# A change to a kernel

A Trainium2 kernel in Tile for eight cores. Each change is traced through the code before it is run; then its result is given, and at the end why.

## The inputs

From the reference program:

~~~python
kernel_name = 'mk_flamingo_gated_d1_seqx_r4_0173ec'
~~~

The reference program's inputs, by name, type and shape, before any split over the cores:

~~~text
x: bfloat16 [4, 512, 256]
ctx_1024: bfloat16 [4, 512, 256]
g_xattn: bfloat16 [1]
g_ffn: bfloat16 [1]
L0_xattn_Wq: bfloat16 [256, 256]
L0_xattn_bq: bfloat16 [256]
L0_xattn_Wk: bfloat16 [256, 256]
L0_xattn_bk: bfloat16 [256]
L0_xattn_Wv: bfloat16 [256, 256]
L0_xattn_bv: bfloat16 [256]
L0_xattn_Wo: bfloat16 [256, 256]
L0_xattn_bo: bfloat16 [256]
L0_ffn_w_router: bfloat16 [256, 8]
L0_ffn_fc1_w: bfloat16 [8, 256, 512]
L0_ffn_fc2_w: bfloat16 [8, 256, 256]
L0_ffn_gate_w: bfloat16 [256, 512]
L0_ffn_up_w: bfloat16 [256, 512]
L0_ffn_down_w: bfloat16 [512, 256]
~~~

## The kernel

This version passes the check below.

~~~python
from contextlib import ExitStack
from concourse import mybir
from concourse.masks import make_identity
import concourse.bass as bass
AF = mybir.ActivationFunctionType
ALU = mybir.AluOpType
AX = mybir.AxisListType
ET = mybir.EngineType
BF = mybir.dt.bfloat16
F32 = mybir.dt.float32
F32R = mybir.dt.float32r
SAFE = 280.0
def input_shard_spec():
    return {
        "x": (("core_a", "core_b"), "hbm", None),
        "ctx_1024": (("core_a", "core_b"), None, None),
    }
def kernel(tc, ins, outs):
    nc = tc.nc
    out = outs[0]
    with (
        tc.sbuf_pool(name="const", bufs=1) as cst,
        tc.sbuf_pool(name="work", bufs=2) as wk,
        tc.sbuf_pool(name="pp", bufs=8) as ppool,
        tc.psum_pool(name="ps_m", bufs=2) as ps_m,
        tc.psum_pool(name="ps_o", bufs=1) as ps_o,
        tc.psum_pool(name="ps_y", bufs=1) as ps_y,
        ExitStack() as late,
    ):
        early = ExitStack()
        ps_s = early.enter_context(tc.psum_pool(name="ps_s", bufs=2))
        x_sb = cst.tile([128, 2, 256], BF, name="x_sb")
        c_sb = cst.tile([128, 4, 256], BF, name="c_sb")
        w_sb = {n: cst.tile([128, 2, 256], BF, name=n) for n in ("Wk", "Wq", "Wv", "Wo")}
        def wload(eng, n):
            eng.dma_start(out=w_sb[n][:], in_=ins["L0_xattn_" + n][:, :].rearrange("(t p) d -> p t d", p=128))
        def wload_half(eng, n, t):
            eng.dma_start(out=w_sb[n][:, t, :], in_=ins["L0_xattn_" + n][t * 128:(t + 1) * 128, :])
        xv = ins["x"][0].rearrange("(t p) d -> t p d", p=128)
        cv = ins["ctx_1024"][0].rearrange("(t p) d -> p t d", p=128)
        rows = cst.tile([1, 4, 256], BF, name="rows")
        def row_load(i, n):
            nc.sync.dma_start(out=rows[:, i, :], in_=ins["L0_xattn_" + n][None, :])
        nc.sync.dma_start(out=x_sb[:, 0, :], in_=xv[0])
        wload_half(nc.scalar, "Wk", 0)
        nc.sync.dma_start(out=c_sb[:, 0:2, :], in_=cv[:, 0:2])
        wload_half(nc.scalar, "Wq", 0)
        nc.scalar.preload_act_table(AF.Exp)
        nc.sync.dma_start(out=c_sb[:, 2:4, :], in_=cv[:, 2:4])
        row_load(0, "bq")
        wload_half(nc.sync, "Wk", 1)
        wload_half(nc.sync, "Wq", 1)
        wload(nc.sync, "Wv")
        nc.sync.dma_start(out=x_sb[:, 1, :], in_=xv[1])
        row_load(1, "bv")
        row_load(2, "bo")
        grow = cst.tile([1, 2], BF, name="grow")
        nc.sync.dma_start(out=grow[:, 0:1], in_=ins["g_xattn"][None, :])
        nc.sync.dma_start(out=grow[:, 1:2], in_=ins["g_ffn"][None, :])
        wload(nc.sync, "Wo")
        wr = cst.tile([128, 2, 8], BF, name="wr")
        nc.sync.dma_start(out=wr[:], in_=ins["L0_ffn_w_router"][:, :].rearrange("(t p) e -> p t e", p=128))
        gate = cst.tile([128, 2, 512], BF, name="gate")
        up = cst.tile([128, 2, 512], BF, name="up")
        down = cst.tile([128, 4, 256], BF, name="down")
        fc1 = cst.tile([128, 8, 2, 512], BF, name="fc1")
        fc2 = cst.tile([128, 8, 2, 256], BF, name="fc2")
        nc.sync.dma_start(out=gate[:], in_=ins["L0_ffn_gate_w"][:, :].rearrange("(t p) e -> p t e", p=128))
        nc.sync.dma_start(out=up[:], in_=ins["L0_ffn_up_w"][:, :].rearrange("(t p) e -> p t e", p=128))
        nc.sync.dma_start(out=down[:], in_=ins["L0_ffn_down_w"][:, :].rearrange("(t p) e -> p t e", p=128))
        for e in range(0, 8, 2):
            nc.sync.dma_start(out=fc1[:, e:e + 2], in_=ins["L0_ffn_fc1_w"][e:e + 2].rearrange("e (t p) f -> p e t f", p=128))
            nc.sync.dma_start(out=fc2[:, e:e + 2], in_=ins["L0_ffn_fc2_w"][e:e + 2].rearrange("e (t p) f -> p e t f", p=128))
        warm = cst.tile([128, 512], BF, name="warm")
        nc.vector.memset(warm[:], 0.0)
        ident = cst.tile([128, 128], BF, name="ident")
        make_identity(nc, ident[:])
        mhalf = cst.tile([128, 1], F32, name="mhalf")
        nc.vector.memset(mhalf[:], -0.5)
        ones = cst.tile([1, 128], BF, name="ones")
        nc.vector.memset(ones[:], 1.0)
        c256 = cst.tile([128, 128], BF, name="c256")
        nc.vector.memset(c256[:], 1.0 / 256.0)
        vaug = cst.tile([128, 4, 16, 17], BF, name="vaug")
        nc.vector.memset(vaug[:, :, :, 16:17], 1.0)
        vaug2 = cst.tile([128, 4, 2, 2, 8, 17], BF, name="vaug2")
        pw = ps_s.tile([128, 512], F32, name="s")
        for _ in range(6):
            nc.tensor.matmul(pw[:], lhsT=warm[:, 0:128], rhs=warm[:], start=True, stop=True)
        hmask = cst.tile([128, 8], F32, name="hmask")
        nc.vector.tensor_reduce(out=hmask[:], in_=ident[:].rearrange("p (h s) -> p h s", s=16), axis=AX.X, op=ALU.add)
        hfull = cst.tile([128, 8, 128], BF, name="hfull")
        nc.gpsimd.tensor_copy(out=hfull[:], in_=hmask[:].unsqueeze(2).to_broadcast([128, 8, 128]))
        identf = cst.tile([128, 128], F32, name="identf")
        def ln_stats(src, tag):
            st = wk.tile([128, 6], F32, name="st" + tag)
            nc.vector.bn_stats(out=st[:], in_=src)
            return ln_rest(st, tag)
        def ln_rest(st, tag):
            mv = wk.tile([128, 2], F32, name="mv" + tag)
            nc.vector.bn_aggr(out=mv[:], in_=st[:])
            rs = wk.tile([128, 1], F32, name="rs" + tag)
            ve = wk.tile([128, 1], F32, name="ve" + tag)
            nc.vector.tensor_scalar(out=ve[:], in0=mv[:, 1:2], scalar1=1e-5, scalar2=None, op0=ALU.add)
            nc.gpsimd.tensor_tensor(out=rs[:], in0=ve[:], in1=mhalf[:], op=ALU.pow)
            return mv, rs
        def ln_apply(dst, src, mv, rs):
            nc.vector.tensor_scalar(out=dst, in0=src, scalar1=mv[:, 0:1], scalar2=rs[:], op0=ALU.subtract, op1=ALU.mult)
        def transpose_w(pool, tag, dst, src):
            pt = pool.tile([128, 2, 256], BF, name=tag)
            for ib in range(2):
                for ob in range(2):
                    nc.tensor.transpose(pt[:, ib, ob * 128:(ob + 1) * 128], src[:, ob, ib * 128:(ib + 1) * 128], ident[:])
            nc.vector.tensor_copy(out=dst[:], in_=pt[:])
        def transpose_half(pool, tag, dst, src, ob):
            pt = pool.tile([128, 2, 128], BF, name=tag)
            for ib in range(2):
                nc.tensor.transpose(pt[:, ib, :], src[:, ob, ib * 128:(ib + 1) * 128], ident[:])
            nc.vector.tensor_copy(out=dst[:, :, ob * 128:(ob + 1) * 128], in_=pt[:])
        xln = cst.tile([128, 2, 256], BF, name="xln")
        wkT, wqT, wvT = [cst.tile([128, 2, 256], BF, name=n) for n in ("wkT", "wqT", "wvT")]
        woT = cst.tile([128, 2, 256], F32R, name="woT")
        woTb = cst.tile([128, 2, 256], BF, name="woTb")
        ctxT = cst.tile([128, 2, 512], BF, name="ctxT")
        kT = cst.tile([128, 2, 512], BF, name="kT")
        qn = cst.tile([128, 2, 2, 128], BF, name="qn")
        qz = cst.tile([128, 2, 2, 8, 128], BF, name="qz")
        bqc = cst.tile([128, 2], F32, name="bqc")
        cn = cst.tile([128, 2, 2, 8, 16], F32, name="cn")
        def ctx_transpose(hf, pool, tag, copy):
            pt = pool.tile([128, 2, 256], BF, name=tag)
            for ib in range(2):
                for t in range(2):
                    nc.tensor.transpose(pt[:, ib, t * 128:(t + 1) * 128], c_sb[:, 2 * hf + t, ib * 128:(ib + 1) * 128], ident[:])
            copy(out=ctxT[:, :, hf * 256:(hf + 1) * 256], in_=pt[:])
        def xtrans(t, pool, tag):
            xT = wk.tile([128, 2, 128], BF, name="xT")
            pt = pool.tile([128, 2, 128], BF, name=tag)
            for ib in range(2):
                nc.tensor.transpose(pt[:, ib, :], xln[:, t, ib * 128:(ib + 1) * 128], ident[:])
            nc.vector.tensor_copy(out=xT[:], in_=pt[:])
            return xT
        def kproj(b, pool, tag):
            pk = pool.tile([128, 512], F32, name=tag)
            for hf in range(2):
                for ib in range(2):
                    ks = slice(hf * 256, (hf + 1) * 256)
                    nc.tensor.matmul(pk[:, ks], lhsT=wkT[:, ib, b * 128:(b + 1) * 128], rhs=ctxT[:, ib, ks], start=ib == 0, stop=ib == 1)
            return pk
        def qproj(t, b, xT, first=False):
            pq = ps_m.tile([128, 128], F32, name="m")
            for ib in range(2):
                nc.tensor.matmul(pq[:], lhsT=wqT[:, ib, b * 128:(b + 1) * 128], rhs=xT[:, ib, :], start=ib == 0, stop=ib == 1)
            if first:
                nc.vector.scalar_tensor_tensor(
                    out=qz[:, b, t, 0:2, :], in0=pq[:].unsqueeze(1).to_broadcast([128, 2, 128]), scalar=bqc[:, b:b + 1],
                    in1=hfull[:, 0:2, :], op0=ALU.add, op1=ALU.mult)
            nc.vector.tensor_scalar(out=qn[:, b, t, :], in0=pq[:], scalar1=bqc[:, b:b + 1], scalar2=None, op0=ALU.add)
        def qmask(t, b, h, n):
            nc.vector.tensor_tensor(
                out=qz[:, b, t, h:h + n, :], in0=qn[:, b, t:t + 1, :].to_broadcast([128, n, 128]),
                in1=hfull[:, h:h + n, :], op=ALU.mult)
        def vproj(k2):
            pv = ps_m.tile([128, 2, 256], F32, name="m")
            for kk in range(2):
                kb = 2 * k2 + kk
                for ib in range(2):
                    nc.tensor.matmul(pv[:, kk, :], lhsT=ctxT[:, ib, kb * 128:(kb + 1) * 128], rhs=wvT[:, ib, :], start=ib == 0, stop=ib == 1)
            nc.vector.tensor_copy(out=vaug[:, 2 * k2:2 * k2 + 2, :, 0:16], in_=pv[:].rearrange("p k (h s) -> p k h s", s=16))
        class Att:
            def __init__(self, t):
                self.t = t
                self.p = {}
            def scores(self, i):
                b, h = i // 4, (2 * i) % 8
                s = ps_s.tile([128, 4, 256], F32, name="s")
                for kb in range(4):
                    nc.tensor.matmul(
                        s[:, kb, :], lhsT=kT[:, b, kb * 128:(kb + 1) * 128],
                        rhs=qz[:, b, self.t, h:h + 2, :].rearrange("p h q -> p (h q)"), start=True, stop=True)
                p = ppool.tile([128, 4, 2, 128], BF, name="p")
                nc.scalar.activation(out=p[:].rearrange("p k h q -> p (k h q)"), in_=s[:].rearrange("p k q -> p (k q)"), func=AF.Exp, scale=0.25)
                self.p[i] = p
            def pv(self, i):
                if i == 0:
                    self.po = (ps_y if self.t else ps_o).tile([128, 16, 17], F32, name="y" if self.t else "po")
                p = self.p.pop(i)
                for hh in range(2):
                    h = 2 * i + hh
                    for kb in range(4):
                        nc.tensor.matmul(self.po[:, h, :], lhsT=p[:, kb, hh, :], rhs=vaug[:, kb, h, :], start=kb == 0, stop=kb == 3)
            def normalise(self):
                rc = wk.tile([128, 16], F32, name="rc")
                nc.vector.reciprocal(out=rc[:], in_=self.po[:, :, 16])
                nc.vector.tensor_tensor(
                    out=cn[:, :, self.t], in0=self.po[:, :, 0:16].rearrange("p (b h) s -> p b h s", b=2),
                    in1=rc[:].rearrange("p (b h) -> p b h", b=2).unsqueeze(3).to_broadcast([128, 2, 8, 16]), op=ALU.mult)
        def safe_attention():
            cnv = cn[:].rearrange("p b t h s -> p b (t h) s")
            qzv = qz[:].rearrange("p b t h q -> p b (t h) q")
            vv = vaug2[:].rearrange("p k b t h s -> p k b (t h) s")
            for t in range(2):
                nc.vector.tensor_copy(out=vaug2[:, :, :, t], in_=vaug[:].rearrange("p k (b h) s -> p k b h s", b=2))
            for b in range(2):
                with tc.For_i(0, 16) as i:
                    vh = wk.tile([128, 4, 17], BF, name="vh")
                    nc.vector.tensor_copy(out=vh[:], in_=vv[:, :, b, bass.ds(i, 1), :].rearrange("p k a s -> p k (a s)"))
                    s = ps_m.tile([128, 512], F32, name="m")
                    nc.tensor.matmul(s[:], lhsT=qzv[:, b, bass.ds(i, 1), :].rearrange("p a q -> p (a q)"), rhs=kT[:, b, :], start=True, stop=True)
                    nm = wk.tile([128, 1], F32, name="nm")
                    nc.vector.reduce_max(out=nm[:], in_=s[:], axis=AX.X)
                    nc.vector.tensor_scalar(out=nm[:], in0=nm[:], scalar1=-0.25, scalar2=None, op0=ALU.mult)
                    p = wk.tile([128, 512], BF, name="psafe")
                    nc.scalar.activation(out=p[:], in_=s[:], func=AF.Exp, scale=0.25, bias=nm[:])
                    ptp = ps_m.tile([128, 4, 128], BF, name="m")
                    for kb in range(4):
                        nc.tensor.transpose(ptp[:, kb, :], p[:, kb * 128:(kb + 1) * 128], ident[:])
                    pT = wk.tile([128, 4, 128], BF, name="psafeT")
                    nc.vector.tensor_copy(out=pT[:], in_=ptp[:])
                    po = ps_o.tile([128, 17], F32, name="po")
                    for kb in range(4):
                        nc.tensor.matmul(po[:], lhsT=pT[:, kb, :], rhs=vh[:, kb, :], start=kb == 0, stop=kb == 3)
                    rc = wk.tile([128, 1], F32, name="rcs")
                    nc.vector.reciprocal(out=rc[:], in_=po[:, 16:17])
                    nc.vector.tensor_scalar(out=cnv[:, b, bass.ds(i, 1), :].rearrange("p a s -> p (a s)"), in0=po[:, 0:16], scalar1=rc[:], scalar2=None, op0=ALU.mult)
        tg = cst.tile([128, 2], F32, name="tg")
        borow = cst.tile([1, 256], BF, name="borow")
        wrc = cst.tile([128, 2, 8], F32, name="wrc")
        class Post:
            def __init__(self, t):
                self.t = t
                self.x1 = wk.tile([128, 256], F32, name="x1")
                self.x2T = wk.tile([128, 2, 128], BF, name="x2T")
                self.x2s = wk.tile([128, 8, 2, 128], BF, name="x2s")
                self.se = wk.tile([128, 8], BF, name="se")
            def run(self, copy):
                t, x1, x2T = self.t, self.x1, self.x2T
                ptt = ps_m.tile([128, 2, 128], F32, name="m")
                for ib in range(2):
                    nc.tensor.transpose(ptt[:, ib, :], cn[:, ib, t].rearrange("p h s -> p (h s)"), identf[:])
                cT = wk.tile([128, 2, 128], F32R, name="cT")
                nc.vector.tensor_copy(out=cT[:], in_=ptt[:])
                px = ps_m.tile([128, 256], F32, name="m")
                nc.tensor.matmul(px[:], lhsT=ones[:], rhs=borow[:], start=True, stop=False)
                yield
                for ib in range(2):
                    nc.tensor.matmul(px[:], lhsT=cT[:, ib, :], rhs=woT[:, ib, :], start=False, stop=ib == 1)
                nc.vector.scalar_tensor_tensor(out=x1[:], in0=px[:], scalar=tg[:, 0:1], in1=x_sb[:, t, :], op0=ALU.mult, op1=ALU.add)
                mv, rs = ln_stats(x1[:], "b")
                yield
                p1 = ps_m.tile([128, 2, 128], F32, name="m")
                for ib in range(2):
                    nc.tensor.transpose(p1[:, ib, :], x1[:, ib * 128:(ib + 1) * 128], identf[:])
                x1T = wk.tile([128, 2, 128], F32, name="x1T")
                copy(out=x1T[:], in_=p1[:])
                x2 = wk.tile([128, 256], BF, name="x2")
                ln_apply(x2[:], x1[:], mv, rs)
                yield
                pl = ps_m.tile([128, 8], F32, name="m")
                for ib in range(2):
                    nc.tensor.matmul(pl[:], lhsT=x1T[:, ib, :], rhs=wrc[:, ib, :], start=ib == 0, stop=ib == 1)
                mx = wk.tile([128, 8], F32, name="mx")
                nc.vector.max(out=mx[:], in_=pl[:])
                df = wk.tile([128, 1], F32, name="df")
                nc.vector.tensor_scalar(out=df[:], in0=mx[:, 0:1], scalar1=mx[:, 1:2], scalar2=rs[:], op0=ALU.subtract, op1=ALU.mult)
                th = wk.tile([128, 1], F32, name="th")
                nc.scalar.activation(out=th[:], in_=df[:], func=AF.Tanh, scale=0.5)
                m1 = wk.tile([128, 8], F32, name="m1")
                nc.vector.tensor_scalar(out=m1[:], in0=pl[:], scalar1=mx[:, 0:1], scalar2=None, op0=ALU.is_ge)
                c2 = wk.tile([128, 8], F32, name="c2")
                nc.vector.tensor_scalar(out=c2[:], in0=pl[:], scalar1=mx[:, 1:2], scalar2=0.5, op0=ALU.is_ge, op1=ALU.mult)
                dd = wk.tile([128, 8], F32, name="dd")
                nc.vector.tensor_tensor(out=dd[:], in0=m1[:], in1=c2[:], op=ALU.subtract)
                yield
                p2 = ps_m.tile([128, 2, 128], BF, name="m")
                for ib in range(2):
                    nc.tensor.transpose(p2[:, ib, :], x2[:, ib * 128:(ib + 1) * 128], ident[:])
                nc.vector.tensor_copy(out=x2T[:], in_=p2[:])
                nc.vector.scalar_tensor_tensor(out=self.se[:], in0=dd[:], scalar=th[:], in1=c2[:], op0=ALU.mult, op1=ALU.add)
            def spread(self, hf, copy):
                x2T, se = self.x2T, self.se
                sb = wk.tile([128, 4, 128], BF, name="sb")
                pe = ps_o.tile([128, 4, 128], F32, name="po")
                for q in range(4):
                    e = 4 * hf + q
                    nc.tensor.matmul(pe[:, q, :], lhsT=se[:, e:e + 1].to_broadcast([128, 128]), rhs=ident[:], start=True, stop=True)
                copy(out=sb[:], in_=pe[:])
                for q in range(4):
                    e = 4 * hf + q
                    eng = nc.gpsimd if q % 2 else nc.vector
                    eng.tensor_tensor(out=self.x2s[:, e], in0=x2T[:], in1=sb[:, q:q + 1, :].to_broadcast([128, 2, 128]), op=ALU.mult)
        class Ffn:
            def __init__(self, post):
                self.post = post
                self.h = {}
            def unit(self, u):
                self.up(u, ps_f.tile([128, 512], F32, name="f")[:])
                self.silu(u)
            def up(self, u, ph):
                po = self.post
                for m in range(4):
                    for ib in range(2):
                        if u < 2:
                            w = (gate if m < 2 else up)[:, ib, u * 256 + (m % 2) * 128:u * 256 + (m % 2 + 1) * 128]
                            r = po.x2T[:, ib, :]
                        else:
                            w = fc1[:, u - 2, ib, m * 128:(m + 1) * 128]
                            r = po.x2T[:, ib, :] if m < 2 else po.x2s[:, u - 2, ib, :]
                        nc.tensor.matmul(ph[:, m * 128:(m + 1) * 128], lhsT=w, rhs=r, start=ib == 0, stop=ib == 1)
                self.h[u] = ph
            def silu(self, u):
                ph = self.h[u]
                sl = wk.tile([128, 256], BF, name="sl", bufs=3)
                nc.scalar.activation(out=sl[:], in_=ph[:, 0:256], func=AF.Silu)
                self.h[u] = (ph, sl)
            def mul(self, u):
                ph, sl = self.h[u]
                h = wk.tile([128, 2, 128], BF, name="h", bufs=12)
                nc.vector.tensor_tensor(out=h[:].rearrange("p a b -> p (a b)"), in0=ph[:, 256:512], in1=sl[:], op=ALU.mult)
                self.h[u] = h
            def fc2(self, u, c=None):
                if u == 0:
                    w = 256 if c is None else 128
                    self.y = getattr(self, "y", {})
                    self.y[c] = (ps_o if c else ps_y).tile([128, w], F32, name="po" if c else "y")
                h = self.h[u]
                for kb in range(2):
                    w = down[:, 2 * u + kb, :] if u < 2 else fc2[:, u - 2, kb, :]
                    if c is not None:
                        w = w[:, c * 128:(c + 1) * 128]
                    nc.tensor.matmul(self.y[c][:], lhsT=h[:, kb, :], rhs=w, start=u == 0 and kb == 0, stop=u == 9 and kb == 1)
            def finish(self, c=None):
                t = self.post.t
                cs = slice(0, 256) if c is None else slice(c * 128, (c + 1) * 128)
                nc.vector.scalar_tensor_tensor(
                    out=mine[t if c is None else t + c][:], in0=self.y[c][:], scalar=tg[:, 1:2], in1=self.post.x1[:, cs], op0=ALU.mult, op1=ALU.add)
        order = ExitStack()
        order.enter_context(tc.manual_schedule(engines={ET.PE, ET.Activation, ET.DVE, ET.Pool}))
        mvA, rsA = ln_stats(x_sb[:, 0, :], "a")
        nc.gpsimd.tensor_copy(out=identf[:], in_=ident[:])
        transpose_half(ps_m, "m", wkT, w_sb["Wk"], 0)
        ln_apply(xln[:, 0, :], x_sb[:, 0, :], mvA, rsA)
        ctx_transpose(0, ps_y, "y", nc.scalar.copy)
        transpose_half(ps_m, "m", wqT, w_sb["Wq"], 0)
        xT = xtrans(0, ps_o, "po")
        ctx_transpose(1, ps_m, "m", nc.vector.tensor_copy)
        stB = wk.tile([128, 6], F32, name="stB")
        pbq = ps_o.tile([128, 2], F32, name="po")
        for ib in range(2):
            nc.tensor.matmul(pbq[:, ib:ib + 1], lhsT=rows[:, 0, ib * 128:(ib + 1) * 128], rhs=ones[:, 0:1], start=True, stop=True)
        nc.vector.tensor_copy(out=bqc[:], in_=pbq[:])
        pk0 = kproj(0, ps_s, "s")
        nc.scalar.copy(out=kT[:, 0, :], in_=pk0[:])
        qproj(0, 0, xT, first=True)
        transpose_half(ps_y, "y", wkT, w_sb["Wk"], 1)
        qmask(0, 0, 2, 2)
        transpose_half(ps_m, "m", wqT, w_sb["Wq"], 1)
        A, B = Att(0), Att(1)
        A.scores(0)
        A.scores(1)
        pk1 = kproj(1, ps_y, "y")
        qmask(0, 0, 4, 4)
        transpose_w(ps_m, "m", wvT, w_sb["Wv"])
        vproj(0)
        A.scores(2)
        nc.vector.tensor_copy(out=kT[:, 1, :], in_=pk1[:])
        qproj(0, 1, xT)
        qmask(0, 1, 0, 4)
        vproj(1)
        A.scores(3)
        A.pv(0)
        qmask(0, 1, 4, 4)
        nc.vector.bn_stats(out=stB[:], in_=x_sb[:, 1, :])
        mvB, rsB = ln_rest(stB, "a")
        A.scores(4)
        A.pv(1)
        ln_apply(xln[:, 1, :], x_sb[:, 1, :], mvB, rsB)
        A.scores(5)
        xT = xtrans(1, ps_y, "y")
        A.pv(2)
        qm = cst.tile([128, 2], F32, name="qm")
        km = cst.tile([128, 2], F32, name="km")
        nc.vector.tensor_reduce(out=km[:], in_=kT[:], axis=AX.X, op=ALU.max, apply_absolute_value=True)
        A.scores(6)
        A.pv(3)
        qproj(1, 0, xT)
        qproj(1, 1, xT)
        qmask(1, 0, 0, 8)
        A.scores(7)
        A.pv(4)
        qmask(1, 1, 0, 8)
        B.scores(0)
        A.pv(5)
        pb = ps_m.tile([128, 4], F32, name="m")
        for ib in range(2):
            nc.tensor.matmul(pb[:, ib:ib + 1], lhsT=rows[:, 1, ib * 128:(ib + 1) * 128], rhs=ones[:, 0:1], start=True, stop=True)
        nc.tensor.matmul(pb[:, 2:4], lhsT=ones[:], rhs=grow[:], start=True, stop=True)
        bvc = cst.tile([128, 2], BF, name="bvc")
        gc = cst.tile([128, 2], F32, name="gc")
        nc.vector.tensor_copy(out=bvc[:], in_=pb[:, 0:2])
        nc.vector.tensor_copy(out=gc[:], in_=pb[:, 2:4])
        nc.scalar.activation(out=tg[:], in_=gc[:], func=AF.Tanh)
        transpose_w(ps_m, "m", woTb, w_sb["Wo"])
        nc.gpsimd.tensor_copy(out=woT[:], in_=woTb[:])
        B.scores(1)
        A.pv(6)
        A.pv(7)
        A.normalise()
        pbo = ps_m.tile([1, 256], F32, name="m")
        for ib in range(2):
            nc.tensor.matmul(pbo[:], lhsT=bvc[:, ib:ib + 1], rhs=woTb[:, ib, :], start=ib == 0, stop=ib == 1)
        nc.vector.tensor_tensor(out=borow[:], in0=pbo[:], in1=rows[:, 2, :], op=ALU.add)
        pwr = ps_m.tile([128, 8], F32, name="m")
        for ib in range(2):
            nc.tensor.matmul(pwr[:], lhsT=c256[:], rhs=wr[:, ib, :], start=ib == 0, stop=ib == 1)
        for ib in range(2):
            nc.vector.tensor_tensor(out=wrc[:, ib, :], in0=wr[:, ib, :], in1=pwr[:], op=ALU.subtract)
        post = [Post(0), Post(1)]
        ga = post[0].run(nc.vector.tensor_copy)
        B.scores(2)
        B.pv(0)
        next(ga)
        B.scores(3)
        next(ga)
        B.pv(1)
        B.scores(4)
        next(ga)
        B.pv(2)
        B.scores(5)
        next(ga)
        B.pv(3)
        B.scores(6)
        next(ga, None)
        B.pv(4)
        fa, fb = Ffn(post[0]), Ffn(post[1])
        B.scores(7)
        for u in range(2):
            fa.up(u, ps_m.tile([128, 512], F32, name="m")[:])
        B.pv(5)
        post[0].spread(0, nc.vector.tensor_copy)
        B.pv(6)
        early_h = [ps_s.tile([128, 2, 512], F32, name="s")]
        for u in range(2, 4):
            fa.up(u, early_h[0][:, u - 2, :])
        B.pv(7)
        B.normalise()
        gb = post[1].run(nc.scalar.copy)
        early_h.append(ps_s.tile([128, 2, 512], F32, name="s"))
        for u in range(4, 6):
            fa.up(u, early_h[1][:, u - 4, :])
        fa.silu(0)
        fa.silu(1)
        fa.mul(0)
        fa.mul(1)
        next(gb)
        fa.silu(2)
        fa.silu(3)
        fa.fc2(0)
        fa.mul(2)
        next(gb)
        fa.mul(3)
        fa.fc2(1)
        post[0].spread(1, nc.scalar.copy)
        fa.silu(4)
        fa.silu(5)
        early.close()
        ps_f = late.enter_context(tc.psum_pool(name="ps_f", bufs=4, reuse_waits="tile"))
        bm = cst.tile([1, 16], F32, name="bm")
        bms = cst.tile([1, 8, 16], F32, name="bms")
        bx = cst.tile([1, 1], F32, name="bx")
        fl = cst.tile([1, 1], mybir.dt.int32, name="fl")
        qk = cst.tile([128, 2], F32, name="qk")
        def bound(b):
            nc.vector.tensor_reduce(out=qm[:, b:b + 1], in_=qn[:, b].rearrange("p t q -> p (t q)"), axis=AX.X, op=ALU.max, apply_absolute_value=True)
        def bound2():
            nc.vector.tensor_tensor(out=qk[:], in0=qm[:], in1=km[:], op=ALU.mult)
            pf = ps_m.tile([1, 2, 8], F32, name="m")
            for b in range(2):
                nc.tensor.matmul(pf[:, b, :], lhsT=qk[:, b:b + 1], rhs=hmask[:], start=True, stop=True)
            nc.vector.tensor_copy(out=bm[:], in_=pf[:].rearrange("p b h -> p (b h)"))
        def flagged():
            nc.vector.tensor_reduce(out=bx[:], in_=bms[:].rearrange("p r h -> p (r h)"), axis=AX.X, op=ALU.max)
            nc.vector.tensor_scalar(out=fl[:], in0=bx[:], scalar1=SAFE, scalar2=None, op0=ALU.is_ge)
        mine = [cst.tile([128, w], BF, name="mine%d" % i) for i, w in enumerate((256, 128, 128))]
        every = [cst.tile([128, 8, 256], BF, name="every%d" % i) for i in range(2)]
        part = [every[0][:], every[1][:, :, 0:128], every[1][:, :, 128:256]]
        ov = out.rearrange("b (h t p) d -> t p (b h) d", p=128, h=2)
        def send(cc, i):
            inc = cc.remote_dma_broadcast_einops(part[i], mine[i][:], remote_sem=cc.sems[i], repeat="R p f -> S p R f")
            cc.wait_inc(cc.sems[i], inc, acquire=[part[i]])
            if i != 1:
                nc.sync.dma_start(out=ov[min(i, 1)], in_=every[min(i, 1)][:])
        seq = [(fa, u) for u in range(10)] + [(fb, u) for u in range(10)]
        with tc.collective(replica_groups=[list(range(8))], shared_outs=[bms[:]] + [e[:] for e in every], sems=4) as cc:
            def share():
                inc = cc.remote_dma_broadcast_einops(bms[:], bm[:], remote_sem=cc.sems[3], repeat="R p f -> S p R f")
                cc.wait_inc(cc.sems[3], inc, acquire=[bms[:]])
            stages = {7: lambda: next(gb), 8: lambda: next(gb, None), 13: lambda: bound(0), 14: lambda: bound(1), 15: bound2, 16: share,
                      9: lambda: post[1].spread(0, nc.scalar.copy), 10: lambda: post[1].spread(1, nc.scalar.copy)}
            def down_proj(i, c=0):
                f, u = seq[i]
                if f is fa:
                    f.fc2(u)
                else:
                    f.fc2(u, c)
            down_proj(2)
            for i in range(6, len(seq)):
                f, u = seq[i]
                f.unit(u)
                if i == 6:
                    next(gb)
                    fa.mul(4)
                f, u = seq[i - 1]
                f.mul(u)
                stages.get(i, lambda: None)()
                down_proj(i - 3)
                if i == 12:
                    fa.finish()
                    send(cc, 0)
            down_proj(17)
            fb.mul(9)
            for v in range(1):
                fb.fc2(v, 1)
            down_proj(18)
            for v in range(1, 6):
                fb.fc2(v, 1)
            down_proj(19)
            fb.finish(0)
            send(cc, 1)
            for v in range(6, 10):
                fb.fc2(v, 1)
            fb.finish(1)
            send(cc, 2)
            flagged()
        order.close()
        flag = nc.values_load(fl[0:1, 0:1], min_val=0, max_val=1)
        with tc.If(flag, preferred_fallthrough_block=False):
            safe_attention()
            for t in range(2):
                po = Post(t)
                for _ in po.run(nc.vector.tensor_copy):
                    pass
                for hf in range(2):
                    po.spread(hf, nc.vector.tensor_copy)
                f = Ffn(po)
                for u in range(10):
                    f.unit(u)
                    f.mul(u)
                    for c in (0, 1) if t else (None,):
                        f.fc2(u, c)
                for c in (0, 1) if t else (None,):
                    f.finish(c)
            with tc.collective(replica_groups=[list(range(8))], shared_outs=[e[:] for e in every], sems=3) as cc:
                for i in range(3):
                    send(cc, i)
~~~

## The check

Each version is built for the chip and then run in the instruction-level simulator with its race detector on. The run must end, and the outputs must be finite and agree with the reference within bounds. A version can fail by a data race, a semaphore race, a deadlock, NaN or inf, wrong values, a read of memory that it has not written, or a refusal by the build. The simulator fills memory that was never written with NaN and refuses most reads of bytes that still belong to an earlier tile. Tile gives a tile its slot at its first write; tiles of one tag take their slots in the order in which the code first writes them, while other ready work may be reordered; a deadlock over slots is found when the kernel is built.

## Change 1, to the kernel above

~~~diff
--- before.py
+++ after.py
@@ -43,10 +43,9 @@
             nc.sync.dma_start(out=rows[:, i, :], in_=ins["L0_xattn_" + n][None, :])
         nc.sync.dma_start(out=x_sb[:, 0, :], in_=xv[0])
         wload_half(nc.scalar, "Wk", 0)
-        nc.sync.dma_start(out=c_sb[:, 0:2, :], in_=cv[:, 0:2])
+        nc.sync.dma_start(out=c_sb[:], in_=cv)
         wload_half(nc.scalar, "Wq", 0)
         nc.scalar.preload_act_table(AF.Exp)
-        nc.sync.dma_start(out=c_sb[:, 2:4, :], in_=cv[:, 2:4])
         row_load(0, "bq")
         wload_half(nc.sync, "Wk", 1)
         wload_half(nc.sync, "Wq", 1)
@@ -85,12 +84,8 @@
         nc.vector.memset(vaug[:, :, :, 16:17], 1.0)
         vaug2 = cst.tile([128, 4, 2, 2, 8, 17], BF, name="vaug2")
         pw = ps_s.tile([128, 512], F32, name="s")
-        for _ in range(6):
+        for _ in range(5):
             nc.tensor.matmul(pw[:], lhsT=warm[:, 0:128], rhs=warm[:], start=True, stop=True)
-        hmask = cst.tile([128, 8], F32, name="hmask")
-        nc.vector.tensor_reduce(out=hmask[:], in_=ident[:].rearrange("p (h s) -> p h s", s=16), axis=AX.X, op=ALU.add)
-        hfull = cst.tile([128, 8, 128], BF, name="hfull")
-        nc.gpsimd.tensor_copy(out=hfull[:], in_=hmask[:].unsqueeze(2).to_broadcast([128, 8, 128]))
         identf = cst.tile([128, 128], F32, name="identf")
         def ln_stats(src, tag):
             st = wk.tile([128, 6], F32, name="st" + tag)
@@ -133,12 +128,12 @@
                 for t in range(2):
                     nc.tensor.transpose(pt[:, ib, t * 128:(t + 1) * 128], c_sb[:, 2 * hf + t, ib * 128:(ib + 1) * 128], ident[:])
             copy(out=ctxT[:, :, hf * 256:(hf + 1) * 256], in_=pt[:])
-        def xtrans(t, pool, tag):
+        def xtrans(t, pool, tag, copy=nc.vector.tensor_copy):
             xT = wk.tile([128, 2, 128], BF, name="xT")
             pt = pool.tile([128, 2, 128], BF, name=tag)
             for ib in range(2):
                 nc.tensor.transpose(pt[:, ib, :], xln[:, t, ib * 128:(ib + 1) * 128], ident[:])
-            nc.vector.tensor_copy(out=xT[:], in_=pt[:])
+            copy(out=xT[:], in_=pt[:])
             return xT
         def kproj(b, pool, tag):
             pk = pool.tile([128, 512], F32, name=tag)
@@ -156,8 +151,8 @@
                     out=qz[:, b, t, 0:2, :], in0=pq[:].unsqueeze(1).to_broadcast([128, 2, 128]), scalar=bqc[:, b:b + 1],
                     in1=hfull[:, 0:2, :], op0=ALU.add, op1=ALU.mult)
             nc.vector.tensor_scalar(out=qn[:, b, t, :], in0=pq[:], scalar1=bqc[:, b:b + 1], scalar2=None, op0=ALU.add)
-        def qmask(t, b, h, n):
-            nc.vector.tensor_tensor(
+        def qmask(t, b, h, n, eng=nc.vector):
+            eng.tensor_tensor(
                 out=qz[:, b, t, h:h + n, :], in0=qn[:, b, t:t + 1, :].to_broadcast([128, n, 128]),
                 in1=hfull[:, h:h + n, :], op=ALU.mult)
         def vproj(k2):
@@ -336,21 +331,26 @@
                     out=mine[t if c is None else t + c][:], in0=self.y[c][:], scalar=tg[:, 1:2], in1=self.post.x1[:, cs], op0=ALU.mult, op1=ALU.add)
         order = ExitStack()
         order.enter_context(tc.manual_schedule(engines={ET.PE, ET.Activation, ET.DVE, ET.Pool}))
+        hmask = cst.tile([128, 8], F32, name="hmask")
+        nc.vector.tensor_reduce(out=hmask[:], in_=ident[:].rearrange("p (h s) -> p h s", s=16), axis=AX.X, op=ALU.add)
+        hfull = cst.tile([128, 8, 128], BF, name="hfull")
+        nc.gpsimd.tensor_copy(out=hfull[:], in_=hmask[:].unsqueeze(2).to_broadcast([128, 8, 128]))
         mvA, rsA = ln_stats(x_sb[:, 0, :], "a")
         nc.gpsimd.tensor_copy(out=identf[:], in_=ident[:])
         transpose_half(ps_m, "m", wkT, w_sb["Wk"], 0)
         ln_apply(xln[:, 0, :], x_sb[:, 0, :], mvA, rsA)
+        transpose_half(ps_m, "m", wqT, w_sb["Wq"], 0)
         ctx_transpose(0, ps_y, "y", nc.scalar.copy)
-        transpose_half(ps_m, "m", wqT, w_sb["Wq"], 0)
-        xT = xtrans(0, ps_o, "po")
         ctx_transpose(1, ps_m, "m", nc.vector.tensor_copy)
+        xT = xtrans(0, ps_o, "po", nc.scalar.copy)
         stB = wk.tile([128, 6], F32, name="stB")
         pbq = ps_o.tile([128, 2], F32, name="po")
         for ib in range(2):
             nc.tensor.matmul(pbq[:, ib:ib + 1], lhsT=rows[:, 0, ib * 128:(ib + 1) * 128], rhs=ones[:, 0:1], start=True, stop=True)
         nc.vector.tensor_copy(out=bqc[:], in_=pbq[:])
         pk0 = kproj(0, ps_s, "s")
-        nc.scalar.copy(out=kT[:, 0, :], in_=pk0[:])
+        for hf in range(2):
+            nc.scalar.copy(out=kT[:, 0, hf * 256:(hf + 1) * 256], in_=pk0[:, hf * 256:(hf + 1) * 256])
         qproj(0, 0, xT, first=True)
         transpose_half(ps_y, "y", wkT, w_sb["Wk"], 1)
         qmask(0, 0, 2, 2)
@@ -358,37 +358,38 @@
         A, B = Att(0), Att(1)
         A.scores(0)
         A.scores(1)
-        pk1 = kproj(1, ps_y, "y")
         qmask(0, 0, 4, 4)
         transpose_w(ps_m, "m", wvT, w_sb["Wv"])
-        vproj(0)
+        pk1 = kproj(1, ps_y, "y")
         A.scores(2)
         nc.vector.tensor_copy(out=kT[:, 1, :], in_=pk1[:])
+        vproj(0)
         qproj(0, 1, xT)
         qmask(0, 1, 0, 4)
-        vproj(1)
-        A.scores(3)
-        A.pv(0)
-        qmask(0, 1, 4, 4)
         nc.vector.bn_stats(out=stB[:], in_=x_sb[:, 1, :])
         mvB, rsB = ln_rest(stB, "a")
+        A.scores(3)
+        vproj(1)
+        qmask(0, 1, 4, 4)
         A.scores(4)
+        A.pv(0)
         A.pv(1)
         ln_apply(xln[:, 1, :], x_sb[:, 1, :], mvB, rsB)
         A.scores(5)
         xT = xtrans(1, ps_y, "y")
         A.pv(2)
         qm = cst.tile([128, 2], F32, name="qm")
-        km = cst.tile([128, 2], F32, name="km")
-        nc.vector.tensor_reduce(out=km[:], in_=kT[:], axis=AX.X, op=ALU.max, apply_absolute_value=True)
+        km = cst.tile([128, 2, 2], F32, name="km")
         A.scores(6)
         A.pv(3)
         qproj(1, 0, xT)
         qproj(1, 1, xT)
-        qmask(1, 0, 0, 8)
+        qmask(1, 0, 0, 4)
+        qmask(1, 0, 4, 4, nc.gpsimd)
+        qmask(1, 1, 0, 4, nc.gpsimd)
+        qmask(1, 1, 4, 4, nc.gpsimd)
         A.scores(7)
         A.pv(4)
-        qmask(1, 1, 0, 8)
         B.scores(0)
         A.pv(5)
         pb = ps_m.tile([128, 4], F32, name="m")
@@ -434,10 +435,10 @@
         B.pv(4)
         fa, fb = Ffn(post[0]), Ffn(post[1])
         B.scores(7)
+        post[0].spread(0, nc.vector.tensor_copy)
         for u in range(2):
             fa.up(u, ps_m.tile([128, 512], F32, name="m")[:])
         B.pv(5)
-        post[0].spread(0, nc.vector.tensor_copy)
         B.pv(6)
         early_h = [ps_s.tile([128, 2, 512], F32, name="s")]
         for u in range(2, 4):
@@ -470,10 +471,16 @@
         bx = cst.tile([1, 1], F32, name="bx")
         fl = cst.tile([1, 1], mybir.dt.int32, name="fl")
         qk = cst.tile([128, 2], F32, name="qk")
-        def bound(b):
-            nc.vector.tensor_reduce(out=qm[:, b:b + 1], in_=qn[:, b].rearrange("p t q -> p (t q)"), axis=AX.X, op=ALU.max, apply_absolute_value=True)
+        def extremes(n):
+            if n < 4:
+                b, hf = n // 2, n % 2
+                o, v = km[:, hf, b:b + 1], kT[:, b, hf * 256:(hf + 1) * 256]
+            else:
+                o, v = qm[:, n - 4:n - 3], qn[:, n - 4].rearrange("p t q -> p (t q)")
+            nc.vector.tensor_reduce(out=o, in_=v, axis=AX.X, op=ALU.max, apply_absolute_value=True)
         def bound2():
-            nc.vector.tensor_tensor(out=qk[:], in0=qm[:], in1=km[:], op=ALU.mult)
+            nc.vector.tensor_tensor(out=qk[:], in0=km[:, 0], in1=km[:, 1], op=ALU.max)
+            nc.vector.tensor_tensor(out=qk[:], in0=qk[:], in1=qm[:], op=ALU.mult)
             pf = ps_m.tile([1, 2, 8], F32, name="m")
             for b in range(2):
                 nc.tensor.matmul(pf[:, b, :], lhsT=qk[:, b:b + 1], rhs=hmask[:], start=True, stop=True)
@@ -495,7 +502,8 @@
             def share():
                 inc = cc.remote_dma_broadcast_einops(bms[:], bm[:], remote_sem=cc.sems[3], repeat="R p f -> S p R f")
                 cc.wait_inc(cc.sems[3], inc, acquire=[bms[:]])
-            stages = {7: lambda: next(gb), 8: lambda: next(gb, None), 13: lambda: bound(0), 14: lambda: bound(1), 15: bound2, 16: share,
+            stages = {7: lambda: next(gb), 8: lambda: next(gb, None), 17: bound2, 18: share,
+                      **{11 + n: (lambda n=n: extremes(n)) for n in range(6)},
                       9: lambda: post[1].spread(0, nc.scalar.copy), 10: lambda: post[1].spread(1, nc.scalar.copy)}
             def down_proj(i, c=0):
                 f, u = seq[i]
~~~

### Trace

1. The hunks, in diff order.
 - Context load: two `c_sb` DMAs become one, `c_sb[:]` from `cv`, both [128, 4, 256].
 - Warm-up: 6 matmuls into `pw` become 5. `hmask` and `hfull` leave this place.
 - `xtrans` gains `copy`; `qmask` gains `eng`.
 - `hmask`/`hfull` reappear inside `manual_schedule`.
 - Early PSUM order: the `wqT` half goes before both context transposes, and `xT` after them with an ACT copy. `kT[:, 0]` is copied in two ACT halves.
 - Middle order: `pk1`, `vproj(0)`, `vproj(1)`, `A.pv(0)` and the `stB` statistics move. `km` becomes [128, 2, 2] and its mid-kernel reduce goes. Three `qmask` calls go to Pool.
 - `post[0].spread(0, ...)` moves before `fa.up` for units 0 and 1.
 - `bound` becomes `extremes(n)`; `bound2` gains a max.
 - `stages`: `extremes` at 11..16, `bound2` at 17, `share` at 18.

2. Context DMA. `cv` is the access pattern from `rearrange("(t p) d -> p t d", p=128)`, so it can be passed without a slice, as `wload` passes its rearranged source. Does it cover all four blocks? The old loads filled 0:2 and 2:4 of dim 1; the whole is 0:4. `ctx_transpose(hf)` reads `c_sb[:, 2 * hf + t, ...]`, indices 0..3, all written by the one DMA. Closed.

3. Names. `qproj` and `qmask` name `hfull` in their bodies, yet it is assigned after their `def`. Is it bound at the first call? It is a kernel-scope variable read when called, and the first call, `qproj(0, 0, xT, first=True)`, comes after the assignment. `bound2` uses `hmask`, also assigned by then. The default arguments `nc.vector` and `nc.vector.tensor_copy` exist when the functions are defined. `ident` is written by `make_identity` before the reduce. Closed.

4. Start of the ordered section. DVE: the `hmask` reduce, `bn_stats`, `bn_aggr`, `ve`, the `wkT` copy, `ln_apply`, the `wqT` copy, the `ctxT` second-half copy, `bqc`. Pool: `hfull`, `rsA`, `identf`. Could Pool and DVE block each other? `hfull` needs `hmask`, the first ordered DVE instruction; `rsA` needs `ve`, before `ln_apply`; `ln_apply` needs `rsA`. Every edge goes forward in code order. No cycle.

5. Tag "m", two slots, in first-write order: `wkT` half 0, `wqT` half 0, context half 1, `qproj(0,0)`, `wqT` half 1, `wvT`, `vproj(0)`, `qproj(0,1)`, `vproj(1)`, `qproj(1,0)`, `qproj(1,1)`, `pb`. Each tile needs the readers of the tile two before it.
 - Context half 1 needs the `wkT` copy, emitted before it.
 - `wvT` needs the two DVE reads in `qproj(0,0)`, both before it.
 - `vproj(1)` needs the `vaug` copy of `vproj(0)`, earlier on DVE.
 - `pb` needs the `qn` write of `qproj(1,0)`, earlier.
 No reader comes after the writer that needs its slot.

6. Tag "po", one slot: `xT` of half 0, `pbq`, `A.po`, then the `pe` of `spread`. The `xT` reader is now on ACT, and `pbq` waits for it. Does that ACT copy wait on anything later? ACT runs the `ctxT` copy for half 0, then the `xT` copy. The PE transposes behind them are in that order too, with context half 1 between, which only needs the `wkT` copy and `c_sb`. Closed.
 Tag "y", one slot: context half 0 (ACT), `wkT` half 1 (DVE), `pk1` (DVE copy to `kT`), `xT` of half 1 (DVE), `B.po`. `pk1` now follows `transpose_w`, so the `wkT` half-1 copy is long issued, and it supplies the `wkT` columns 128:256 that `kproj(1)` reads.

7. Halved `kT` copy. Ranges 0:256 and 256:512 of `pk0` go to the same columns of `kT[:, 0]`. `scores(0)` reads all four 128-column blocks, covered. `pk0` is [128, 512] F32, one bank; ACT reads it and PE's next "s" tile is another slot. Tile orders same-bank access of two engines. Closed.

8. Middle order on PE: scores 0, 1, transposes for `wvT`, `pk1`, scores 2, `vproj(0)`, `qproj(0,1)`, scores 3, `vproj(1)`, scores 4, pv 0, pv 1, scores 5. On DVE: `qmask(0,0,4,4)`, `wvT`, `kT[:, 1]`, `vaug`, `qn`, `qmask(0,1,0,4)`, `stB` and the rest, `vaug`, `qmask(0,1,4,4)`, `ln_apply`.
 - Scores 2 (b 0, heads 4:6) needs `qmask(0,0,4,4)`, before it.
 - Scores 4 (i // 4 = 1, h = 0) needs `kT[:, 1]` and `qz[:, 1, 0, 0:2]`, both written.
 - `pv(0)` reads `vaug[:, kb, h, :]` for kb 0..3; both `vproj` calls precede it, and column 16 was set by the memset.
 - `ppool` has 8 slots; five `p` tiles live before `pv(0)`. Two "s" slots turn over on the Exp of two units earlier, which needs nothing later.
 No cycle, no unwritten read.

9. Pool `qmask`. Are the operands legal on GpSimd? `qn`, `hfull` and `qz` are SBUF bf16 tiles, no PSUM; the Trainium skill's PSUM page forbids Pool only PSUM operands. Heads for t = 1: b 0 gets 0:4 on DVE and 4:8 on Pool; b 1 gets 0:4 and 4:8 on Pool. All 16 are covered once. The calls are `qmask(t, b, h, n)`: `(1,0,0,4)`, `(1,0,4,4)`, `(1,1,0,4)`, `(1,1,4,4)`. Each follows both `qproj(1, b)` calls that write `qn`. `B.scores(2)` waits for Pool; Pool's earlier work is `rsB`, whose `ve` is on DVE well before. Tile makes the semaphores. Closed.

10. `spread(0)` moved. It needs `se` and `x2T`, written by the last `next(ga, None)`, which precedes it. The "po" slot was held by `A.po`, whose reads ended in `A.normalise()`; B accumulates in "y". PE issues four matmuls, DVE copies `sb`, then Pool and DVE multiply into `x2s[:, 0..3]`. Units 2..5 read `x2s[:, 0..3]` later. `fa.up(0)` and `fa.up(1)` take the two "m" slots as the `run` tiles are finished. Closed.

11. `extremes`, by hand. n = 0: b 0, hf 0, `km[:, 0, 0:1]` from `kT[:, 0, 0:256]`. n = 3: b 1, hf 1, `km[:, 1, 1:2]` from `kT[:, 1, 256:512]`. n = 5: `qm[:, 1:2]` from `qn[:, 1]` flattened to 256. Every `km` and `qm` element is written once, by stages 11..16. The `n=n` default binds each value. Are `kT` and `qn` still intact? Nothing writes them after the projections.
 `bound2` at 17: `km[:, 0]` and `km[:, 1]` are [128, 2] indexed by b, so the max is over the halves, as one reduce over 512 gave. Then `qk` times `qm` in place, with the same access per element; Tile orders the two DVE instructions. `pf` takes an "m" slot, last used by `gb`, which ends at stage 8.

12. `share` at 18. `bm` is written at 17. Semaphore `cc.sems[3]` has one user; the sends use 0, 1, 2. Order of issue is still send 0 (i = 12), share, send 1, send 2, then `flagged()` reads `bms`, acquired by the wait. Last trip i = 19 has no stage. Could cores wait crosswise? Each core issues the broadcasts in the same order, and no broadcast depends on a later one. Closed.

13. Weighing. No fault was met. The riskiest new access is the read of `qz` by `B.scores(2)` and later, now written by Pool; it closes with `qmask(1, 0, 4, 4, nc.gpsimd)` and the next two calls standing before `B.scores(0)`, every head written once. The one-slot tags "po" and "y" close by their readers all coming earlier in code order. The forecast is a pass.

Verdict before the run: it passes the check (chance of passing: 90 in 100).

### Result

The version passed the check.

## Why change 1 passed

A near version read memory that it had not written, or went out of bounds:

~~~text
concourse.bass_interp.WorkerFailure: Worker process crashed during simulation: 1 (exit code 1), 2 (exit code 1), 3 (exit code 1), 4 (exit code 1), 5 (exit code 1), 6 (exit code 1), 7 (exit code 1), 8 (exit code 1)
Worker 1 raised RuntimeError: Attempt to read data for sbuf tensor vaug_169 (id: 25) accessed memory that's partially uninitialized
(The other workers' errors are in this exception's `raised`, and on stderr.)
~~~

From that version to this one:

~~~diff
--- before.py
+++ after.py
@@ -370,8 +370,8 @@
         mvB, rsB = ln_rest(stB, "a")
         A.scores(3)
-        A.pv(0)
         vproj(1)
         qmask(0, 1, 4, 4)
         A.scores(4)
+        A.pv(0)
         A.pv(1)
         ln_apply(xln[:, 1, :], x_sb[:, 1, :], mvB, rsB)
~~~

The easiest break is the order of `vproj(1)` and `A.pv(0)`. In `pv(0)` every head sums four matmuls with `rhs=vaug[:, kb, h, :]`, kb 0 to 3. The copy in `vproj(k2)` fills `vaug[:, 2 * k2:2 * k2 + 2, :, 0:16]`, so blocks 2 and 3 come only from `vproj(1)`.

In this version `vproj(1)` stands after `A.scores(3)`, and `A.pv(0)` only after `A.scores(4)`, so both copies are written before the first read. The kernel before the change had the same protection: `vproj(1)`, `A.scores(3)`, `A.pv(0)`.

The near version puts `A.pv(0)` before `vproj(1)`. At that read, blocks 2 and 3 hold only column 16, from `nc.vector.memset(vaug[:, :, :, 16:17], 1.0)`. That fits the message: `vaug_169` is "partially uninitialized". The message does not name the reader, but the move of `A.pv(0)` is the only difference, and every other read of `vaug` stands after `vproj(1)` in both versions, so the reader is `A.pv(0)`.

The rule comes from the code and the message: a dependency follows the order in which accesses are written, so a read placed first cannot wait for a later write. That write can only be held behind the read. Neither version was run on a chip.

The trace in hindsight. The forecast was right. Step 8 decided it: "both `vproj` calls precede it, and column 16 was set by the memset", for kb 0 to 3, exactly the condition that the near version broke. Step 13 gave first place to the `qz` read by `B.scores(2)`; the near run shows the `vaug` read as a place that really fails.

Step 6 is false where it says context half 1 "only needs the `wkT` copy and `c_sb`": its transposes also read `ident[:]`. That is written earlier, so the conclusion stands.

The pass settles, for the simulator, the Pool `qmask` calls, the slot turnover of "m", "po" and "y", and the order of `share` among the sends.

To carry over. When a change moves a consumer such as `A.pv(0)` among the producers of one tile, list every block the consumer reads and check that each producer of those blocks stands earlier in the code, since a memset of one column does not cover the rest.
